# A change to a kernel

A Trainium2 kernel in Tile for eight cores. Each change is traced through the code before it is run; then its result is given, and at the end why.

## The reference

~~~python
import numpy as np
import jax
import jax.numpy as jnp
def _softmax(x, axis=-1):
    return jax.nn.softmax(x, axis=axis)
def _gelu(x):
    return jax.nn.gelu(x, approximate=True)
def _silu(x):
    return jax.nn.silu(x)
def _sigmoid(x):
    return jax.nn.sigmoid(x)
def _layernorm(x, axis=-1, eps=1e-5):
    m = jnp.mean(x, axis=axis, keepdims=True)
    v = jnp.var(x, axis=axis, keepdims=True)
    return (x - m) / jnp.sqrt(v + eps)
def _scatter_add(tgt, idx, src, axis=0):
    return tgt.at[idx].add(src)
def _segment_sum(src, seg, n):
    return jax.ops.segment_sum(src, seg, n)
kernel_name = 'mk_adj_preln_d2_adj_512_a17071'
def setup_float32(seed: int = 0):
    np.random.seed(seed)
    _w = jnp.asarray
    def _rec_inputs():
        import jax
        import jax.numpy as jnp
        _gk = jax.random.key(0)
        x = -0.0002928 + 1 * jax.random.normal(jax.random.fold_in(_gk, 1), (32, 512, 512), jnp.float32)
        _a = jax.random.bernoulli(jax.random.fold_in(_gk, 2), 0.015625, (512, 512))
        _a = jnp.logical_or(_a, jnp.eye(512, dtype=bool))
        _af = _a.astype(jnp.float32)
        adj = _af
        return x, adj
    x, adj = _rec_inputs()
    def _L0_gnn_setup():
        import jax, jax.numpy as jnp
        import numpy as np
        B, N, D = (4, 2048, 512)
        H, HD = (8, 64)
        key = jax.random.key(0)
        ks = jax.random.split(key, 6)
        x = jax.random.normal(ks[0], (B, N, D), dtype=jnp.float32)
        adj = (jax.random.uniform(ks[1], (N, N)) < 0.1).astype(jnp.float32)
        adj = jnp.maximum(adj, jnp.eye(N, dtype=jnp.float32))
        s = 0.02
        Wq = jax.random.normal(ks[2], (D, H * HD), dtype=jnp.float32) * s
        Wk = jax.random.normal(ks[3], (D, H * HD), dtype=jnp.float32) * s
        Wv = jax.random.normal(ks[4], (D, H * HD), dtype=jnp.float32) * s
        bq = jnp.zeros((H * HD,), dtype=jnp.float32)
        bk = jnp.zeros((H * HD,), dtype=jnp.float32)
        bv = jnp.zeros((H * HD,), dtype=jnp.float32)
        return {'x': x, 'adj': adj, 'Wq': Wq, 'bq': bq, 'Wk': Wk, 'bk': bk, 'Wv': Wv, 'bv': bv}
    _L0_gnn_all = _L0_gnn_setup()
    _L0_gnn_in = {k: v for k, v in _L0_gnn_all.items() if k in ('Wq', 'bq', 'Wk', 'bk', 'Wv', 'bv', )}
    del _L0_gnn_all
    def _L1_gnn_setup():
        import jax, jax.numpy as jnp
        import numpy as np
        B, N, F_IN, F_OUT = (16, 2048, 512, 512)
        key = jax.random.key(0)
        k1, k2, k3 = jax.random.split(key, 3)
        x = jax.random.normal(k1, (B, N, F_IN), dtype=jnp.float32)
        adj = jax.random.uniform(k2, (N, N), dtype=jnp.float32)
        bound = np.sqrt(6.0 / F_OUT)
        weight = jax.random.uniform(k3, (F_IN, F_OUT), dtype=jnp.float32, minval=-bound, maxval=bound)
        bias = jnp.zeros((F_OUT,), dtype=jnp.float32)
        return {'x': x, 'adj': adj, 'weight': weight, 'bias': bias}
    _L1_gnn_all = _L1_gnn_setup()
    _L1_gnn_in = {k: v for k, v in _L1_gnn_all.items() if k in ('weight', 'bias', )}
    del _L1_gnn_all
    return {
        "x": x,
        "adj": adj,
        "L0_gnn_Wq": _L0_gnn_in["Wq"],
        "L0_gnn_bq": _L0_gnn_in["bq"],
        "L0_gnn_Wk": _L0_gnn_in["Wk"],
        "L0_gnn_bk": _L0_gnn_in["bk"],
        "L0_gnn_Wv": _L0_gnn_in["Wv"],
        "L0_gnn_bv": _L0_gnn_in["bv"],
        "L1_gnn_weight": _L1_gnn_in["weight"],
        "L1_gnn_bias": _L1_gnn_in["bias"],
    }
def reference_float32(x, adj, L0_gnn_Wq, L0_gnn_bq, L0_gnn_Wk, L0_gnn_bk, L0_gnn_Wv, L0_gnn_bv, L1_gnn_weight, L1_gnn_bias):
    import jax
    import jax.numpy as jnp
    def _L0_gnn_ref(x, adj, Wq, bq, Wk, bk, Wv, bv):
        import jax, jax.numpy as jnp
        import numpy as np
        B, N, D = (4, 2048, 512)
        H, HD = (8, 64)
        b, n, _ = x.shape
        q = (x @ Wq + bq).reshape(b, n, H, HD)
        k = (x @ Wk + bk).reshape(b, n, H, HD)
        v = (x @ Wv + bv).reshape(b, n, H, HD)
        scores = jnp.einsum('bihd,bjhd->bhij', q, k) / jnp.sqrt(jnp.float32(HD))
        mask = jnp.where(adj == 0, jnp.float32(-1000000000.0), jnp.float32(0.0))
        scores = scores + mask[None, None, :, :]
        weights = jax.nn.softmax(scores, axis=-1)
        out = jnp.einsum('bhij,bjhd->bihd', weights, v)
        return out.reshape(b, n, H * HD)
    def _L1_gnn_ref(x, adj, weight, bias):
        import jax, jax.numpy as jnp
        import numpy as np
        B, N, F_IN, F_OUT = (16, 2048, 512, 512)
        deg = adj.sum(axis=1)
        deg_inv_sqrt = jnp.where(deg > 0, jax.lax.rsqrt(deg), 0.0)
        norm_adj = adj * deg_inv_sqrt[:, None] * deg_inv_sqrt[None, :]
        support = jnp.einsum('bni,io->bno', x, weight)
        output = jnp.einsum('nm,bmo->bno', norm_adj, support)
        return output + bias
    h = jnp.maximum(_layernorm(x, axis=-1), 0.0)
    x = x + _L0_gnn_ref(h, adj, L0_gnn_Wq, L0_gnn_bq, L0_gnn_Wk, L0_gnn_bk, L0_gnn_Wv, L0_gnn_bv)
    h = jnp.maximum(_layernorm(x, axis=-1), 0.0)
    x = x + _L1_gnn_ref(h, adj, L1_gnn_weight, L1_gnn_bias)
    return x
_drawn_inputs = setup_float32
def setup_float32(seed=0):
    import zlib
    import numpy as np
    out = dict(_drawn_inputs(seed))
    spreads = {'L0_gnn_bq': (0.0, 0.8),
     'L0_gnn_bk': (0.0, 0.8),
     'L0_gnn_bv': (0.0, 0.1),
     'L1_gnn_bias': (0.0, 0.1)}
    factors = {'L0_gnn_Wq': 8.0, 'L0_gnn_Wk': 8.0}
    for name, (base, spread) in spreads.items():
        noise = np.random.default_rng([zlib.crc32(name.encode()), seed]).standard_normal(out[name].shape)
        drawn = base * np.exp(spread * noise) if base else spread * noise
        out[name] = jnp.asarray(drawn.astype(out[name].dtype))
    for name, factor in factors.items():
        out[name] = (out[name] * factor).astype(out[name].dtype)
    return out
def setup_inputs():
    return {k: jnp.asarray(v).astype(jnp.bfloat16) for k, v in setup_float32(0).items()}
def reference(**inputs):
    out = reference_float32(**{k: v.astype(jnp.float32) for k, v in inputs.items()})
    return jax.tree.map(lambda v: v.astype(jnp.bfloat16), out)
~~~

## The kernel

This version passes the check below.

~~~python
from concourse import mybir
import concourse.bass as bass
from concourse import replica_groups as rg
from concourse.masks import make_identity
ACT = mybir.ActivationFunctionType
ALU = mybir.AluOpType
F32 = mybir.dt.float32
BF16 = mybir.dt.bfloat16
NB = 4
T = 4
D = 512
H = 8
HD = 64
VW = HD + 1
EPS = 1e-5
def input_shard_spec():
    return {"x": (("core_a", "core_b", "hbm"), None, None)}
def kernel(tc, ins, outs):
    nc = tc.nc
    out = outs[0]
    x = ins["x"]
    from contextlib import ExitStack
    with ExitStack() as st:
        const = st.enter_context(tc.tile_pool(name="const", bufs=1))
        work = st.enter_context(tc.tile_pool(name="work", bufs=2))
        small = st.enter_context(tc.tile_pool(name="small", bufs=4))
        psS = st.enter_context(tc.tile_pool(name="psS", bufs=2, space=bass.MemoryType.PSUM))
        psV = st.enter_context(tc.tile_pool(name="psV", bufs=1, space=bass.MemoryType.PSUM))
        psG = st.enter_context(tc.tile_pool(name="psG", bufs=3, space=bass.MemoryType.PSUM))
        xs = [const.tile([128, T, D], BF16, name=f"x{b}") for b in range(NB)]
        xv = [x[b].rearrange("(p i) d -> p i d", p=128) for b in range(NB)]
        wq = const.tile([128, 4, D], BF16, name="wq")
        wk = const.tile([128, 4, D], BF16, name="wk")
        wv = const.tile([128, 4, D], BF16, name="wv")
        wl = const.tile([128, 4, D], BF16, name="wl")
        adj = const.tile([128, T, D], BF16, name="adj")
        bqk = const.tile([128, 2, 4], BF16, name="bqk")
        bv = const.tile([128, D], BF16, name="bv")
        bl = const.tile([128, D], BF16, name="bl")
        wview = lambda k: ins[k].rearrange("(c p) o -> p c o", p=128)
        for i in range(T):
            eng = nc.sync if i % 2 == 0 else nc.scalar
            eng.dma_start(out=xs[0][:, i, :], in_=xv[0][:, i, :])
        with nc.allow_non_contiguous_dma("per-partition biases"):
            nc.scalar.dma_start(out=bqk[:, 0, :], in_=ins["L0_gnn_bq"].rearrange("(c p) -> p c", p=128))
            nc.scalar.dma_start(out=bqk[:, 1, :], in_=ins["L0_gnn_bk"].rearrange("(c p) -> p c", p=128))
        nc.sync.dma_start(out=wq[:], in_=wview("L0_gnn_Wq"))
        nc.sync.dma_start(out=wk[:], in_=wview("L0_gnn_Wk"))
        nc.sync.dma_start(out=adj[:], in_=ins["adj"].rearrange("(p i) m -> p i m", p=128))
        nc.sync.dma_start(out=wv[:], in_=wview("L0_gnn_Wv"))
        nc.sync.dma_start(out=bv[:], in_=ins["L0_gnn_bv"][:].partition_broadcast(128))
        nc.sync.dma_start(out=xs[1][:], in_=xv[1])
        nc.sync.dma_start(out=wl[:], in_=wview("L1_gnn_weight"))
        nc.sync.dma_start(out=bl[:], in_=ins["L1_gnn_bias"][:].partition_broadcast(128))
        nc.sync.dma_start(out=xs[2][:], in_=xv[2])
        nc.sync.dma_start(out=xs[3][:], in_=xv[3])
        ident = const.tile([128, 128], BF16, name="ident")
        make_identity(nc, ident[:])
        mhalf = const.tile([128, 4], F32, name="mhalf")
        nc.gpsimd.memset(mhalf[:], -0.5)
        vaug = [const.tile([128, T, H, VW], BF16, name=f"vaug{k}") for k in range(2)]
        for k in range(2):
            nc.gpsimd.memset(vaug[k][:, :, :, HD:VW], 1.0)
        adjT = const.tile([128, T, D], BF16, name="adjT")
        maskT = const.tile([128, T, D], BF16, name="maskT")
        dis = const.tile([128, T], F32, name="dis")
        rcp_all = const.tile([128, NB, T, H], F32, name="rcp_all")
        def layernorm_stats(src, i, mv, rstd):
            stats = small.tile([128, 6], F32, name="stats", bufs=8)
            nc.vector.bn_stats(stats[:], src[:, i, :])
            nc.vector.bn_aggr(mv[:, i, :], stats[:])
        def rsqrt(mv, rstd, sl):
            ve = small.tile([128, T], F32, name="ve")
            n = sl.stop - sl.start
            nc.vector.tensor_scalar(ve[:, 0:n], mv[:, sl, 1], EPS, None, op0=ALU.add)
            nc.gpsimd.tensor_tensor(rstd[:, sl], ve[:, 0:n], mhalf[:, 0:n], op=ALU.pow)
        hTs, QTs, KTs, x2s = {}, {}, {}, {}
        xns = {}
        def ln1(b):
            mv = small.tile([128, T, 2], F32, name="mv1")
            rstd = small.tile([128, T], F32, name="rstd1")
            xn = work.tile([128, T, D], BF16, name="xn")
            xns[b] = xn
            step = 1 if b == 0 else T
            for i0 in range(0, T, step):
                for i in range(i0, i0 + step):
                    layernorm_stats(xs[b], i, mv, rstd)
                rsqrt(mv, rstd, slice(i0, i0 + step))
                for i in range(i0, i0 + step):
                    nc.vector.tensor_scalar(xn[:, i, :], xs[b][:, i, :], mv[:, i, 0:1], rstd[:, i:i + 1],
                                            op0=ALU.subtract, op1=ALU.mult)
        def transp(b, half):
            if half == 0:
                hTs[b] = work.tile([128, 4, D], BF16, name="hT")
            ps = psG.tile([128, 2, D], BF16, name="psg")
            for c in range(2):
                for i in range(T):
                    dt = 2 * half + c
                    nc.tensor.transpose(ps[:, c, i * 128:(i + 1) * 128], xns[b][:, i, dt * 128:(dt + 1) * 128], ident[:])
            nc.scalar.activation(hTs[b][:, 2 * half:2 * half + 2, :], ps[:], ACT.Relu)
        def proj_qk(b, p, which):
            dst = QTs if which == 0 else KTs
            if p == 0:
                dst[b] = work.tile([128, 4, D], BF16, name="QT" if which == 0 else "KT")
            w = wq if which == 0 else wk
            ps = psG.tile([128, D], F32, name="psg")
            for c in range(4):
                nc.tensor.matmul(ps[:], w[:, c, p * 128:(p + 1) * 128], hTs[b][:, c, :], start=c == 0, stop=c == 3)
            if which == 0:
                nc.scalar.activation(dst[b][:, p, :], ps[:], ACT.Identity, bias=bqk[:, 0, p:p + 1])
            else:
                nc.vector.tensor_scalar(dst[b][:, p, :], ps[:], bqk[:, 1, p:p + 1], None, op0=ALU.add)
        def proj_v(b, j):
            ps = psG.tile([128, D], F32, name="psg")
            for c in range(4):
                nc.tensor.matmul(ps[:], hTs[b][:, c, j * 128:(j + 1) * 128], wv[:, c, :], start=c == 0, stop=c == 3)
            nc.scalar.copy(vaug[b % 2][:, j, :, 0:HD], ps[:].rearrange("p (h d) -> p h d", h=H))
        ws = {}
        def scores(b, p, g):
            if g == 0:
                ws[b, p] = work.tile([128, T, 2, D], BF16, name="w")
            w = ws[b, p]
            tiles = []
            for jj in range(2):
                j = 2 * g + jj
                ps = psS.tile([128, 2, D], F32, name="pss")
                for hh in range(2):
                    r = slice(64 * hh, 64 * hh + 64)
                    nc.tensor.matmul(ps[:, hh, :], KTs[b][r, p, j * 128:(j + 1) * 128], QTs[b][r, p, :], start=True, stop=True)
                tiles.append((j, ps))
            for j, ps in tiles:
                nc.scalar.activation(w[:, j, :, :], ps[:], ACT.Exp, scale=0.125)
                nc.vector.tensor_tensor(w[:, j, :, :], w[:, j, :, :],
                                        maskT[:, j, :].unsqueeze(1).to_broadcast([128, 2, D]), op=ALU.mult)
        def attend(b, p, half):
            if p == 0 and half == 0:
                x2s[b] = work.tile([128, T, D], BF16, name="x2", bufs=3)
            w = ws[b, p]
            ps = psV.tile([128, 2, 2, VW], F32, name="psv")
            for ii in range(2):
                i = 2 * half + ii
                for hh in range(2):
                    for j in range(T):
                        nc.tensor.matmul(ps[:, ii, hh, :], w[:, j, hh, i * 128:(i + 1) * 128],
                                         vaug[b % 2][:, j, 2 * p + hh, :], start=j == 0, stop=j == T - 1)
            rc = rcp_all[:, b, 2 * half:2 * half + 2, 2 * p:2 * p + 2]
            nc.vector.reciprocal(rc, ps[:, :, :, HD])
            o = x2s[b][:, 2 * half:2 * half + 2, p * 128:(p + 1) * 128].rearrange("p i (h d) -> p i h d", h=2)
            nc.vector.tensor_tensor(o, ps[:, :, :, 0:HD], rc.unsqueeze(3).to_broadcast([128, 2, 2, HD]), op=ALU.mult)
        xb1s, h2s, aTs = {}, {}, {}
        def resid1(b):
            xb1 = work.tile([128, T, D], BF16, name="xb1")
            nc.vector.tensor_tensor(xb1[:], xs[b][:], bv[:].unsqueeze(1).to_broadcast([128, T, D]), op=ALU.add)
            xb1s[b] = xb1
        def ln2(b):
            mv = small.tile([128, T, 2], F32, name="mv2")
            rstd = small.tile([128, T], F32, name="rstd2")
            nmr = small.tile([128, T], F32, name="nmr")
            h2 = work.tile([128, T, D], BF16, name="h2")
            h2s[b] = h2
            x2 = x2s[b]
            for i in range(T):
                nc.vector.tensor_tensor(x2[:, i, :], x2[:, i, :], xb1s[b][:, i, :], op=ALU.add)
                layernorm_stats(x2, i, mv, rstd)
            rsqrt(mv, rstd, slice(0, T))
            nc.vector.scalar_tensor_tensor(nmr[:], mv[:, :, 0], -1.0, rstd[:], op0=ALU.mult, op1=ALU.mult)
            for i in range(T):
                nc.scalar.activation(h2[:, i, :], x2[:, i, :], ACT.Relu, bias=nmr[:, i:i + 1], scale=rstd[:, i:i + 1])
            nc.vector.tensor_tensor(x2[:], x2[:], bl[:].unsqueeze(1).to_broadcast([128, T, D]), op=ALU.add)
        def agg(b, c):
            if c == 0:
                aTs[b] = work.tile([128, 4, D], BF16, name="aT")
            ps = psG.tile([128, D], F32, name="psg")
            for m in range(T):
                nc.tensor.matmul(ps[:], h2s[b][:, m, c * 128:(c + 1) * 128], adjT[:, m, :], start=m == 0, stop=m == T - 1)
            nc.scalar.copy(aTs[b][:, c, :], ps[:])
        outs_sb = {}
        def outp(b, i):
            if i == 0:
                outs_sb[b] = work.tile([128, T, D], BF16, name="osb", bufs=2)
            ps = psG.tile([128, D], F32, name="psg")
            for c in range(4):
                nc.tensor.matmul(ps[:], aTs[b][:, c, i * 128:(i + 1) * 128], wl[:, c, :], start=c == 0, stop=c == 3)
            nc.vector.scalar_tensor_tensor(outs_sb[b][:, i, :], ps[:], dis[:, i:i + 1], x2s[b][:, i, :],
                                           op0=ALU.mult, op1=ALU.add)
        ov = out.rearrange("(r b) (p i) d -> b p r i d", r=8, p=128)
        recv_pool = st.enter_context(tc.tile_pool(name="recv", bufs=1))
        dram_pool = st.enter_context(tc.tile_pool(name="recvd", bufs=1, space=bass.MemoryType.DRAM))
        last = recv_pool.tile([128, 7, T, D], BF16, name="last")
        early = [dram_pool.tile([7, 128, T * D], BF16, name=f"early{b}") for b in range(NB - 1)]
        CH = 2
        cc = st.enter_context(tc.collective(replica_groups=[list(range(8))], sems=NB - 1 + CH,
                                            shared_outs=[last[:]] + [e[:] for e in early]))
        def send(b, piece=None):
            osb = outs_sb[b]
            if piece is None:
                sl = slice(0, T)
                sem = cc.sems[b]
            else:
                sl = slice(piece * T // CH, (piece + 1) * T // CH)
                sem = cc.sems[NB - 1 + piece]
            nc.sync.dma_start(out=ov[b][:, 0, sl, :], in_=osb[:, sl, :])
            for arm in tc.SwitchCoreId([mybir.EngineType.Pool, mybir.EngineType.SP], n=128):
                base = arm.logical - arm.logical % 8
                phys = [rg.logical_to_physical_core_id(base + r, arm.node_id_4) for r in range(8)]
                r = arm.logical % 8
                if r:
                    to = rg.CoreAddress.from_physical(phys[0])
                    mask = rg.get_dma_mask_from_physical(phys[r], phys[0])
                    if piece is None:
                        dst = early[b][r - 1]
                        src = osb[:].rearrange("p i d -> p (i d)")
                    else:
                        dst, src = last[:, r - 1, sl, :], osb[:, sl, :]
                    cc.remote_dma(dst, src, remote_sem=sem, pid=to.pnc, routing_id=to.rid, dma_engine_mask=mask)
                else:
                    total = sum(bin(rg.get_dma_mask_from_physical(phys[q], phys[0])).count("1") for q in range(1, 8))
                    got = early[b][:] if piece is None else last[:]
                    if b == 0:
                        cc.wait_entry_barrier(synchronizes=[got])
                    cc.wait_inc(sem, total, acquire=[got])
                    if piece is None:
                        dst = out.rearrange("(r b) (p i) d -> b r p (i d)", r=8, p=128)[b][1:8]
                        nc.sync.dma_start(out=dst, in_=got)
                    else:
                        nc.sync.dma_start(out=ov[b][:, 1:8, sl, :], in_=last[:, :, sl, :])
        def adj_prep():
            deg = small.tile([128, T], F32, name="deg")
            pos = small.tile([128, T], F32, name="pos")
            for half in range(2):
                ps = psG.tile([128, 2, D], BF16, name="psg")
                for c in range(2):
                    j = 2 * half + c
                    cols = adj[:].rearrange("p i (q j) -> p i q j", j=T)
                    for i in range(T):
                        nc.tensor.transpose(ps[:, c, i * 128:(i + 1) * 128], cols[:, i, :, j], ident[:])
                nc.scalar.copy(adjT[:, 2 * half:2 * half + 2, :], ps[:])
            nc.vector.tensor_scalar(maskT[:], adjT[:], 0.0, None, op0=ALU.not_equal)
            nc.vector.tensor_reduce(deg[:], adj[:], axis=mybir.AxisListType.X, op=ALU.add)
            nc.vector.tensor_scalar(pos[:], deg[:], 0.0, None, op0=ALU.is_gt)
            nc.vector.tensor_scalar(deg[:], deg[:], 1e-30, None, op0=ALU.max)
            nc.gpsimd.tensor_tensor(dis[:], deg[:], mhalf[:], op=ALU.pow)
            nc.vector.tensor_tensor(dis[:], dis[:], pos[:], op=ALU.mult)
            for j in range(T):
                nc.vector.tensor_scalar(adjT[:, j, :], adjT[:, j, :], dis[:, j:j + 1], None, op0=ALU.mult)
        def p_pieces(b):
            r = [lambda: (ln1(b), transp(b, 0)), lambda: transp(b, 1)]
            for p in range(4):
                r += [lambda p=p: proj_qk(b, p, 0), lambda p=p: proj_qk(b, p, 1)]
                if p == 0:
                    r += [lambda j=j: proj_v(b, j) for j in range(T)]
            return r
        def l_pieces(b):
            r = [lambda c=c: agg(b, c) for c in range(4)]
            if b < NB - 1:
                return r + [lambda i=i: outp(b, i) for i in range(3)] + [lambda: (outp(b, 3), send(b))]
            n = T // CH
            return r + [lambda i=i: (outp(b, i), send(b, i // n) if i % n == n - 1 else None) for i in range(T)]
        with tc.manual_schedule(engines={mybir.EngineType.PE}):
            ln1(0)
            transp(0, 0)
            transp(0, 1)
            adj_prep()
            first = p_pieces(0)[2:]
            for f in first[:2]:
                f()
            rest0 = first[2:]
            for b in range(NB):
                fill = list(rest0)
                rest0 = []
                late = []
                if b + 1 < NB:
                    fill += p_pieces(b + 1)
                if b > 0:
                    fill += l_pieces(b - 1)
                if b == NB - 1:
                    late, fill = fill[-2:], fill[:-2]
                resid1(b)
                n = len(fill)
                done = 0
                for s in range(8):
                    p, g = s // 2, s % 2
                    need = 4 + 2 * p if b == 0 and p > 0 else 0
                    while done < need:
                        fill[done]()
                        done += 1
                    scores(b, p, g)
                    upto = max(done, n * (s + 1) // 8, 4 if b == 0 else 0)
                    if b == NB - 1:
                        upto = max(0, n * s // 7)
                    while done < upto:
                        fill[done]()
                        done += 1
                    if s >= 2:
                        attend(b, (s - 2) // 2, s % 2)
                for half in range(2):
                    attend(b, 3, half)
                ln2(b)
                for f in late:
                    f()
            for f in l_pieces(NB - 1):
                f()
~~~

## The check

Each version is built for the chip and then run in the instruction-level simulator with its race detector on. The run must end, and the outputs must be finite and agree with the reference within bounds. A version can fail by a data race, a semaphore race, a deadlock, NaN or inf, wrong values, a read of memory that it has not written, or a refusal by the build. The simulator fills memory that was never written with NaN and refuses most reads of bytes that still belong to an earlier tile. Tile gives a tile its slot at its first write; tiles of one tag take their slots in the order in which the code first writes them, while other ready work may be reordered; a deadlock over slots is found when the kernel is built.

## Change 1, to the kernel above

~~~diff
--- before.py
+++ after.py
@@ -41,11 +41,11 @@
         for i in range(T):
             eng = nc.sync if i % 2 == 0 else nc.scalar
             eng.dma_start(out=xs[0][:, i, :], in_=xv[0][:, i, :])
+        nc.sync.dma_start(out=wq[:], in_=wview("L0_gnn_Wq"))
+        nc.scalar.dma_start(out=wk[:], in_=wview("L0_gnn_Wk"))
         with nc.allow_non_contiguous_dma("per-partition biases"):
-            nc.scalar.dma_start(out=bqk[:, 0, :], in_=ins["L0_gnn_bq"].rearrange("(c p) -> p c", p=128))
-            nc.scalar.dma_start(out=bqk[:, 1, :], in_=ins["L0_gnn_bk"].rearrange("(c p) -> p c", p=128))
-        nc.sync.dma_start(out=wq[:], in_=wview("L0_gnn_Wq"))
-        nc.sync.dma_start(out=wk[:], in_=wview("L0_gnn_Wk"))
+            nc.sync.dma_start(out=bqk[:, 0, :], in_=ins["L0_gnn_bq"].rearrange("(c p) -> p c", p=128))
+            nc.sync.dma_start(out=bqk[:, 1, :], in_=ins["L0_gnn_bk"].rearrange("(c p) -> p c", p=128))
         nc.sync.dma_start(out=adj[:], in_=ins["adj"].rearrange("(p i) m -> p i m", p=128))
         nc.sync.dma_start(out=wv[:], in_=wview("L0_gnn_Wv"))
         nc.sync.dma_start(out=bv[:], in_=ins["L0_gnn_bv"][:].partition_broadcast(128))
@@ -65,30 +65,28 @@
         maskT = const.tile([128, T, D], BF16, name="maskT")
         dis = const.tile([128, T], F32, name="dis")
         rcp_all = const.tile([128, NB, T, H], F32, name="rcp_all")
-        def layernorm_stats(src, i, mv, rstd):
-            stats = small.tile([128, 6], F32, name="stats", bufs=8)
-            nc.vector.bn_stats(stats[:], src[:, i, :])
-            nc.vector.bn_aggr(mv[:, i, :], stats[:])
+        def stats(src, i, mv):
+            st6 = small.tile([128, 6], F32, name="st6", bufs=8)
+            nc.vector.bn_stats(st6[:], src[:, i, :])
+            nc.vector.bn_aggr(mv[:, i, :], st6[:])
         def rsqrt(mv, rstd, sl):
             ve = small.tile([128, T], F32, name="ve")
             n = sl.stop - sl.start
             nc.vector.tensor_scalar(ve[:, 0:n], mv[:, sl, 1], EPS, None, op0=ALU.add)
             nc.gpsimd.tensor_tensor(rstd[:, sl], ve[:, 0:n], mhalf[:, 0:n], op=ALU.pow)
         hTs, QTs, KTs, x2s = {}, {}, {}, {}
-        xns = {}
-        def ln1(b):
-            mv = small.tile([128, T, 2], F32, name="mv1")
-            rstd = small.tile([128, T], F32, name="rstd1")
-            xn = work.tile([128, T, D], BF16, name="xn")
-            xns[b] = xn
-            step = 1 if b == 0 else T
-            for i0 in range(0, T, step):
-                for i in range(i0, i0 + step):
-                    layernorm_stats(xs[b], i, mv, rstd)
-                rsqrt(mv, rstd, slice(i0, i0 + step))
-                for i in range(i0, i0 + step):
-                    nc.vector.tensor_scalar(xn[:, i, :], xs[b][:, i, :], mv[:, i, 0:1], rstd[:, i:i + 1],
-                                            op0=ALU.subtract, op1=ALU.mult)
+        xns, ln1s = {}, {}
+        def ln1_stats(b, i):
+            if i == 0:
+                ln1s[b] = (small.tile([128, T, 2], F32, name="mv1"), small.tile([128, T], F32, name="rstd1"))
+                xns[b] = work.tile([128, T, D], BF16, name="xn")
+            stats(xs[b], i, ln1s[b][0])
+        def ln1_rsqrt(b, i0, i1):
+            rsqrt(*ln1s[b], slice(i0, i1))
+        def ln1_apply(b, i):
+            mv, rstd = ln1s[b]
+            nc.vector.tensor_scalar(xns[b][:, i, :], xs[b][:, i, :], mv[:, i, 0:1], rstd[:, i:i + 1],
+                                    op0=ALU.subtract, op1=ALU.mult)
         def transp(b, half):
             if half == 0:
                 hTs[b] = work.tile([128, 4, D], BF16, name="hT")
@@ -106,8 +104,8 @@
             ps = psG.tile([128, D], F32, name="psg")
             for c in range(4):
                 nc.tensor.matmul(ps[:], w[:, c, p * 128:(p + 1) * 128], hTs[b][:, c, :], start=c == 0, stop=c == 3)
-            if which == 0:
-                nc.scalar.activation(dst[b][:, p, :], ps[:], ACT.Identity, bias=bqk[:, 0, p:p + 1])
+            if which == 0 or p % 2 == 0:
+                nc.scalar.activation(dst[b][:, p, :], ps[:], ACT.Identity, bias=bqk[:, which, p:p + 1])
             else:
                 nc.vector.tensor_scalar(dst[b][:, p, :], ps[:], bqk[:, 1, p:p + 1], None, op0=ALU.add)
         def proj_v(b, j):
@@ -152,21 +150,25 @@
             xb1 = work.tile([128, T, D], BF16, name="xb1")
             nc.vector.tensor_tensor(xb1[:], xs[b][:], bv[:].unsqueeze(1).to_broadcast([128, T, D]), op=ALU.add)
             xb1s[b] = xb1
-        def ln2(b):
-            mv = small.tile([128, T, 2], F32, name="mv2")
-            rstd = small.tile([128, T], F32, name="rstd2")
-            nmr = small.tile([128, T], F32, name="nmr")
-            h2 = work.tile([128, T, D], BF16, name="h2")
-            h2s[b] = h2
+        ln2s = {}
+        def ln2_stats(b, i):
+            if i == 0:
+                ln2s[b] = (small.tile([128, T, 2], F32, name="mv2"), small.tile([128, T], F32, name="rstd2"),
+                           small.tile([128, T], F32, name="nmr"))
+                h2s[b] = work.tile([128, T, D], BF16, name="h2")
             x2 = x2s[b]
-            for i in range(T):
-                nc.vector.tensor_tensor(x2[:, i, :], x2[:, i, :], xb1s[b][:, i, :], op=ALU.add)
-                layernorm_stats(x2, i, mv, rstd)
-            rsqrt(mv, rstd, slice(0, T))
-            nc.vector.scalar_tensor_tensor(nmr[:], mv[:, :, 0], -1.0, rstd[:], op0=ALU.mult, op1=ALU.mult)
-            for i in range(T):
-                nc.scalar.activation(h2[:, i, :], x2[:, i, :], ACT.Relu, bias=nmr[:, i:i + 1], scale=rstd[:, i:i + 1])
-            nc.vector.tensor_tensor(x2[:], x2[:], bl[:].unsqueeze(1).to_broadcast([128, T, D]), op=ALU.add)
+            nc.vector.tensor_tensor(x2[:, i, :], x2[:, i, :], xb1s[b][:, i, :], op=ALU.add)
+            stats(x2, i, ln2s[b][0])
+        def ln2_rsqrt(b, i0, i1):
+            rsqrt(ln2s[b][0], ln2s[b][1], slice(i0, i1))
+        def ln2_apply(b, i0, i1):
+            mv, rstd, nmr = ln2s[b]
+            sl = slice(i0, i1)
+            nc.vector.scalar_tensor_tensor(nmr[:, sl], mv[:, sl, 0], -1.0, rstd[:, sl], op0=ALU.mult, op1=ALU.mult)
+            for i in range(i0, i1):
+                nc.scalar.activation(h2s[b][:, i, :], x2s[b][:, i, :], ACT.Relu, bias=nmr[:, i:i + 1], scale=rstd[:, i:i + 1])
+        def ln2_bias(b):
+            nc.vector.tensor_tensor(x2s[b][:], x2s[b][:], bl[:].unsqueeze(1).to_broadcast([128, T, D]), op=ALU.add)
         def agg(b, c):
             if c == 0:
                 aTs[b] = work.tile([128, 4, D], BF16, name="aT")
@@ -174,6 +176,15 @@
             for m in range(T):
                 nc.tensor.matmul(ps[:], h2s[b][:, m, c * 128:(c + 1) * 128], adjT[:, m, :], start=m == 0, stop=m == T - 1)
             nc.scalar.copy(aTs[b][:, c, :], ps[:])
+        def agg_cols(b, i):
+            if i == 0:
+                aTs[b] = work.tile([128, 4, D], BF16, name="aT")
+            ps = psG.tile([128, 4, 128], F32, name="psg")
+            for c in range(4):
+                for m in range(T):
+                    nc.tensor.matmul(ps[:, c, :], h2s[b][:, m, c * 128:(c + 1) * 128], adjT[:, m, i * 128:(i + 1) * 128],
+                                     start=m == 0, stop=m == T - 1)
+            nc.scalar.copy(aTs[b][:, :, i * 128:(i + 1) * 128], ps[:])
         outs_sb = {}
         def outp(b, i):
             if i == 0:
@@ -188,7 +199,7 @@
         dram_pool = st.enter_context(tc.tile_pool(name="recvd", bufs=1, space=bass.MemoryType.DRAM))
         last = recv_pool.tile([128, 7, T, D], BF16, name="last")
         early = [dram_pool.tile([7, 128, T * D], BF16, name=f"early{b}") for b in range(NB - 1)]
-        CH = 2
+        CH = 4
         cc = st.enter_context(tc.collective(replica_groups=[list(range(8))], sems=NB - 1 + CH,
                                             shared_outs=[last[:]] + [e[:] for e in early]))
         def send(b, piece=None):
@@ -224,79 +235,112 @@
                         nc.sync.dma_start(out=dst, in_=got)
                     else:
                         nc.sync.dma_start(out=ov[b][:, 1:8, sl, :], in_=last[:, :, sl, :])
-        def adj_prep():
-            deg = small.tile([128, T], F32, name="deg")
-            pos = small.tile([128, T], F32, name="pos")
-            for half in range(2):
-                ps = psG.tile([128, 2, D], BF16, name="psg")
-                for c in range(2):
-                    j = 2 * half + c
-                    cols = adj[:].rearrange("p i (q j) -> p i q j", j=T)
-                    for i in range(T):
-                        nc.tensor.transpose(ps[:, c, i * 128:(i + 1) * 128], cols[:, i, :, j], ident[:])
-                nc.scalar.copy(adjT[:, 2 * half:2 * half + 2, :], ps[:])
-            nc.vector.tensor_scalar(maskT[:], adjT[:], 0.0, None, op0=ALU.not_equal)
+        deg = small.tile([128, T], F32, name="deg")
+        pos = small.tile([128, T], F32, name="pos")
+        def adj_transp(half):
+            ps = psG.tile([128, 2, D], BF16, name="psg")
+            cols = adj[:].rearrange("p i (q j) -> p i q j", j=T)
+            for c in range(2):
+                j = 2 * half + c
+                for i in range(T):
+                    nc.tensor.transpose(ps[:, c, i * 128:(i + 1) * 128], cols[:, i, :, j], ident[:])
+            sl = slice(2 * half, 2 * half + 2)
+            nc.scalar.copy(adjT[:, sl, :], ps[:])
+            nc.vector.tensor_scalar(maskT[:, sl, :], adjT[:, sl, :], 0.0, None, op0=ALU.not_equal)
+        def degrees():
             nc.vector.tensor_reduce(deg[:], adj[:], axis=mybir.AxisListType.X, op=ALU.add)
             nc.vector.tensor_scalar(pos[:], deg[:], 0.0, None, op0=ALU.is_gt)
             nc.vector.tensor_scalar(deg[:], deg[:], 1e-30, None, op0=ALU.max)
             nc.gpsimd.tensor_tensor(dis[:], deg[:], mhalf[:], op=ALU.pow)
+        def adj_scale():
             nc.vector.tensor_tensor(dis[:], dis[:], pos[:], op=ALU.mult)
             for j in range(T):
                 nc.vector.tensor_scalar(adjT[:, j, :], adjT[:, j, :], dis[:, j:j + 1], None, op0=ALU.mult)
         def p_pieces(b):
-            r = [lambda: (ln1(b), transp(b, 0)), lambda: transp(b, 1)]
-            for p in range(4):
-                r += [lambda p=p: proj_qk(b, p, 0), lambda p=p: proj_qk(b, p, 1)]
-                if p == 0:
-                    r += [lambda j=j: proj_v(b, j) for j in range(T)]
-            return r
+            qk = lambda p: [lambda: proj_qk(b, p, 0), lambda: proj_qk(b, p, 1)]
+            r = [lambda: transp(b, 0), lambda: transp(b, 1)] + qk(0)
+            r += [lambda j=j: proj_v(b, j) for j in range(T)]
+            return r + qk(1) + qk(2) + qk(3)
         def l_pieces(b):
             r = [lambda c=c: agg(b, c) for c in range(4)]
-            if b < NB - 1:
-                return r + [lambda i=i: outp(b, i) for i in range(3)] + [lambda: (outp(b, 3), send(b))]
-            n = T // CH
-            return r + [lambda i=i: (outp(b, i), send(b, i // n) if i % n == n - 1 else None) for i in range(T)]
-        with tc.manual_schedule(engines={mybir.EngineType.PE}):
-            ln1(0)
-            transp(0, 0)
-            transp(0, 1)
-            adj_prep()
-            first = p_pieces(0)[2:]
-            for f in first[:2]:
+            return r + [lambda i=i: outp(b, i) for i in range(3)] + [lambda: (outp(b, 3), send(b))]
+        def v_pieces(b):
+            v = {s: [] for s in range(8)}
+            if b == 0:
+                v[2] += [degrees]
+                v[3] += [adj_scale]
+                for i in range(T):
+                    v[i] += [lambda i=i: ln1_stats(1, i)]
+                v[3] += [lambda: ln1_rsqrt(1, 0, T)]
+                v[4] += [lambda i=i: ln1_apply(1, i) for i in range(T)]
+            else:
+                v[0] += [lambda i=i: ln2_stats(b - 1, i) for i in range(T)] + [lambda: ln2_rsqrt(b - 1, 0, T)]
+                v[1] += [lambda: ln2_apply(b - 1, 0, T)]
+                v[2] += [lambda: ln2_bias(b - 1)]
+            if b + 2 < NB:
+                for i in range(T):
+                    v[3 + i] += [lambda i=i: ln1_stats(b + 2, i)]
+                v[6] += [lambda: ln1_rsqrt(b + 2, 0, T)]
+                v[7] += [lambda i=i: ln1_apply(b + 2, i) for i in range(T)]
+            v[5] += [lambda: resid1(b)]
+            return v
+        ET = mybir.EngineType
+        with tc.manual_schedule(engines={ET.PE, ET.DVE, ET.Activation, ET.Pool, ET.SP}):
+            for i in range(3):
+                ln1_stats(0, i)
+                ln1_rsqrt(0, i, i + 1)
+            ln1_apply(0, 0)
+            ln1_stats(0, 3)
+            ln1_rsqrt(0, 3, 4)
+            for i in range(1, T):
+                ln1_apply(0, i)
+            first = p_pieces(0)
+            for f in first[:4]:
                 f()
-            rest0 = first[2:]
+            adj_transp(0)
+            adj_transp(1)
             for b in range(NB):
-                fill = list(rest0)
-                rest0 = []
+                P = p_pieces(b + 1) if b + 1 < NB else []
+                L = l_pieces(b - 1) if b > 0 else []
                 late = []
-                if b + 1 < NB:
-                    fill += p_pieces(b + 1)
-                if b > 0:
-                    fill += l_pieces(b - 1)
-                if b == NB - 1:
-                    late, fill = fill[-2:], fill[:-2]
-                resid1(b)
-                n = len(fill)
-                done = 0
+                if b == 0:
+                    own = first[4:]
+                    plan = [own[0:2], own[2:6], own[6:8], own[8:10], P[0:4], P[4:7], P[7:10], P[10:14]]
+                elif b < NB - 1:
+                    plan = [P[0:3], P[3:6], P[6:8] + L[0:1], L[1:4], L[4:7], L[7:8] + P[8:10], P[10:12], P[12:14]]
+                else:
+                    late = L[6:8]
+                    plan = [[], [], L[0:1], L[1:2], L[2:3], L[3:4], L[4:5], L[5:6]]
+                V = v_pieces(b)
                 for s in range(8):
                     p, g = s // 2, s % 2
-                    need = 4 + 2 * p if b == 0 and p > 0 else 0
-                    while done < need:
-                        fill[done]()
-                        done += 1
                     scores(b, p, g)
-                    upto = max(done, n * (s + 1) // 8, 4 if b == 0 else 0)
-                    if b == NB - 1:
-                        upto = max(0, n * s // 7)
-                    while done < upto:
-                        fill[done]()
-                        done += 1
+                    for f in plan[s][:2]:
+                        f()
                     if s >= 2:
                         attend(b, (s - 2) // 2, s % 2)
-                for half in range(2):
-                    attend(b, 3, half)
-                ln2(b)
-                for f in late:
-                    f()
-            for f in l_pieces(NB - 1):
+                    for f in plan[s][2:]:
+                        f()
+                    for f in V[s]:
+                        f()
+                if b < NB - 1:
+                    for half in range(2):
+                        attend(b, 3, half)
+            for half in range(2):
+                b = NB - 1
+                attend(b, 3, half)
+                for i in range(2 * half, 2 * half + 2):
+                    ln2_stats(b, i)
+                ln2_rsqrt(b, 2 * half, 2 * half + 2)
+            for f in late:
                 f()
+            for half in range(2):
+                ln2_apply(b, 2 * half, 2 * half + 2)
+            ln2_bias(b)
+            agg_cols(b, 0)
+            for i in range(1, T):
+                agg_cols(b, i)
+                outp(b, i - 1)
+                send(b, i - 1)
+            outp(b, T - 1)
+            send(b, T - 1)
~~~

### Trace

1. The hunks, in order.
 - Loads: `wk` moves to the scalar queue and the two `bqk` loads move to sync. Destinations are unchanged.
 - `layernorm_stats` becomes `stats` with tag `st6` (8 bufs). `ln1` splits into `ln1_stats`, `ln1_rsqrt`, `ln1_apply`, with tiles `mv1`, `rstd1` (4 bufs) and `xn` (2 bufs) kept in dicts.
 - `proj_qk`: K for even p is evacuated on ScalarE with `bqk[:, which, p:p + 1]`.
 - `ln2` splits into `ln2_stats`, `ln2_rsqrt`, `ln2_apply`, `ln2_bias`. Tags are `mv2`, `rstd2`, `nmr`, `h2`.
 - New `agg_cols` uses one `psg` tile [128,4,128] F32 and writes column blocks of `aT`.
 - `CH` goes from 2 to 4, so there are 7 semaphores and one-row pieces of `last`.
 - `adj_prep` splits into `adj_transp`, `degrees`, `adj_scale`; `deg` and `pos` are allocated outside.
 - `p_pieces` loses `ln1`, and `v_pieces` now places it. `manual_schedule` covers five engines, with hand-written `plan` lists.

2. Loads. `bqk`, `wq` and `wk` are each written whole before `proj_qk(0, 0, 0)`. Tile derives waits from the tiles, not from the queue, so the queue swap leaves every reader with its wait. Closed.

3. ScalarE bias. `bqk[:, 1, p:p + 1]` is a [128,1] operand of the same tile that already served `which == 0`. The Trainium skill states that ScalarE takes a per-partition pointer operand for bias and reads PSUM. The output is bf16 in SBUF. Legal.

4. First batch prologue. `ln1_stats(0, 0)` creates `mv1`, `rstd1` and `xn`. The loop does rows 0, 1, 2 with an rsqrt each, then `ln1_apply(0, 0)`, row 3, then applies 1 to 3. Each apply follows its own rsqrt. `first[:4]` then runs transp(0,0), transp(0,1), Q0 and K0. All four rows of `xns[0]` are written before the transposes read them. Closed by `for i in range(1, T): ln1_apply(0, i)`, which stands above `first = p_pieces(0)`.

5. Adjacency. `adj_transp(0)` and `adj_transp(1)` write `adjT` and `maskT` in halves before `scores(0, 0, 0)`, which reads `maskT`. `degrees` runs in `V[2]` and `adj_scale` in `V[3]` of b=0. The first `agg` is `L[0:1]` in `plan[2]` of b=1. `maskT` is taken before scaling. Closed.

6. Pieces of b=0 against their consumers. `own = first[4:]` holds 10 items: proj_v 0 to 3, Q1, K1, Q2, K2, Q3, K3. s=0 runs v0, v1; s=1 runs v2, v3, Q1, K1; s=2 runs Q2, K2; s=3 runs Q3, K3. scores p=1 is at s=2, p=2 at s=4, p=3 at s=6, and the first attend is at s=2. Every producer is ahead.

7. Now `P = p_pieces(1)` at b=0: `P[0] = transp(1, 0)`, `P[1] = transp(1, 1)`, P[2] and P[3] are Q0 and K0. `plan[4]` is `P[0:4]`. Are the rows of `xns[1]` written by then? The V lists at b=0: `v[i] += [lambda i=i: ln1_stats(1, i)]` fills s=0 to 3, `v[3] += [lambda: ln1_rsqrt(1, 0, T)]`, and `v[4] += [lambda i=i: ln1_apply(1, i) for i in range(T)]`.

 The body for one s is: `scores(b, p, g)`, then `for f in plan[s][:2]`, then attend, then `plan[s][2:]`, then `for f in V[s]`. At s=4 the order is therefore scores(0,2,0), transp(1,0), transp(1,1), attend(0,1,0), Q0, K0, and only then the four `ln1_apply(1, i)`.

 Could `xns[1]` have been written elsewhere? `ln1_stats(1, 0)` in `V[0]` only makes the tile with `xns[b] = work.tile(...)`; `stats` writes `st6` and `mv1`. The only writer of `xns` is `ln1_apply`, and `p_pieces` no longer calls `ln1`. So `nc.tensor.transpose(ps[...], xns[b][:, i, ...], ident[:])` reads all of `xns[1]` before any write to it. No KeyError hides this, since the dict entry exists.

8. Could the scheduler repair that order? Dependencies follow the order in which instructions are traced: the transpose comes first, so the later apply is ordered behind the read rather than before it. PE and DVE are also both in `manual_schedule(engines={...})`, which keeps the written order within each engine, not between the two. The `xn` tile has no slot yet, because a slot comes at the first write. Only `xns[0]` has been written, so the second of the two slots has held no tile. The transposes have no producer for these bytes on any schedule.

9. The other batches. At b=0, `b + 2 = 2`: stats go in v[3] to v[6], rsqrt in v[6], apply in v[7], and transp(2) runs in `plan[0]` of b=1. That is in order. At b=1 batch 3 is handled likewise, with transp(3) in `plan[0]` of b=2. So only batch 1 is off, by one place within s=4.

10. `ln2`. At b=1, `V[0]` runs the stats and rsqrt of batch 0, `V[1]` the apply, `V[2]` the bias. `agg(0, 0)` is in `plan[2]`, after `V[1]`; `outp(0, 0)` is in `plan[4]`, after the bias. `resid1(b)` in `V[5]` precedes the stats that read `xb1s[b]`. At b=3 the last agg pieces use `L[2:3]` to `L[5:6]`, then `late` holds outp(2,2), outp(2,3) and send(2), ahead of `agg_cols(3, 0)`. In order.

11. PSUM and the tail. `psS` takes 4 banks, `psV` 1, `psG` 3, so 8 in all. In `agg_cols`, [128,4,128] F32 is 2048 bytes, one bank. Does a `start` for column block c spoil block c-1? The Trainium skill states that `first_mm` clears bits and not data, and each group here ends before the next starts. The data stays. The final loop writes aT columns for i before `outp(b, i)`. Closed.

12. Sends. `NB - 1 + CH` is 7, and `cc.sems[3 + piece]` reaches index 6. `slice(piece, piece + 1)` covers rows 0 to 3 once each in `last`. Each piece has its own semaphore, so no increments are shared.

13. Weighing. One fault stands, that of step 7: at b=0, s=4 the transposes of batch 1 read `xns[1]` before `ln1_apply(1, i)` writes it. It does not depend on timing. Its form could be a refusal at build for a tile without a slot, or NaN carried onward; but the direct event is a read of memory nothing has written, and that comes before any wrong output. The forecast is a failure by an unwritten read.

Verdict before the run: it reads memory that it has not written, or goes out of bounds (chance of passing: 4 in 100).

### Result

The version produced NaN or inf.

~~~text
concourse.bass_interp.WorkerFailure: Worker process crashed during simulation: 1 (exit code 1), 2 (exit code 1), 3 (exit code 1), 4 (exit code 1), 5 (exit code 1), 6 (exit code 1), 7 (exit code 1), 8 (exit code 1)
Worker 1 raised bass_rust.NonfiniteError: psg_445 has 131072 nan elements, 100%
(The other workers' errors are in this exception's `raised`, and on stderr.)
~~~

## Trying a fix

Step 7 found it. The message's 131072 elements are one 128 × 2 × 512 `psg` tile, as `transp` fills it; 100% NaN fits transposes of wholly unwritten `xns[1]`. The worker list names eight crashes, and its quoted error is worker 1's. The applies belong in `v[3]`, after the rsqrt.

~~~diff
--- before.py
+++ after.py
@@ -273,5 +273,5 @@
                     v[i] += [lambda i=i: ln1_stats(1, i)]
                 v[3] += [lambda: ln1_rsqrt(1, 0, T)]
-                v[4] += [lambda i=i: ln1_apply(1, i) for i in range(T)]
+                v[3] += [lambda i=i: ln1_apply(1, i) for i in range(T)]
             else:
                 v[0] += [lambda i=i: ln2_stats(b - 1, i) for i in range(T)] + [lambda: ln2_rsqrt(b - 1, 0, T)]
~~~

`V[3]` now runs the last `ln1_stats(1, i)`, then `ln1_rsqrt(1, 0, T)`, then all four applies, and `plan[4]` transposes afterwards. `xns[0]` and `xns[1]` fill the two slots of `xn`; `xns[2]` comes in `V[7]`, after the transposes of batch 0. No tile is added. The remaining risk is a fault that the NaN hid in the tail, such as in `agg_cols` or the four sends over seven semaphores; their order holds when recounted. Chance of passing: 88 in 100.

The patched version passed the check.

The run confirms that writing all four rows of `xns[1]` before `plan[4]` cures the fault; the patched version was not run on a chip. The patch adds only that needed order and keeps the split and the five-engine schedule. It gives up placing these applies behind the s=4 pieces. The forecast's "the four sends over seven semaphores" is wrong: the tail's four sends use `cc.sems[3]` to `cc.sems[6]`; seven is the total.

## Why change 1 failed

In straight code Tile makes a reader wait for a write to its tile only if that write is traced before it, so every `ln1_apply(1, i)` must be traced ahead of the transposes of batch 1. Making the tile in `ln1_stats(1, 0)` writes none of it. In the passing kernel `lambda: (ln1(b), transp(b, 0))` kept the write in front of the read.

On a chip there is harm too (not run): batch 1's `hTs[1]` would come from whatever bytes lay in the `xn` slot, since the normalised rows are written only after the read, and the attention of batch 1 would be wrong.

The trace in hindsight. The trace reached the real cause, and step 7 decided it. The event surfaced as NaN in the PSUM tile, a form that step 13 mentioned while it ranked the unwritten read itself first; the build did accept the read, which settles step 13's doubt about a refusal.

Step 10 is false in "the last agg pieces use `L[2:3]` to `L[5:6]`": in `l_pieces(2)` the aggregations are `L[0]` to `L[3]`, so `L[2:3]` and `L[3:4]` hold the last two, and `L[4:5]` and `L[5:6]` hold `outp(2, 0)` and `outp(2, 1)`. The order it concluded still stands.

Step 8's claim that the scheduler keeps the written order within each engine rested on the name `manual_schedule`; the failure and the pass of the patched version agree with it but do not test it alone, because the dependencies follow the traced order as well.

To carry over. When a normalisation step is pulled out of the function that consumed it and both are placed by hand in per-step lists, check for every batch that the writing piece is called before the reading piece, including the order of the lists within one step.
